# Trace-back stage: the exits table moved from the vector engine to gpsimd in four row slices, with its semaphores

A Trainium2 kernel in raw Bass, reviewed for correctness before it was run.

## The reference

~~~python
import numpy as np
import jax
import jax.numpy as jnp
def _softmax(x, axis=-1):
    return jax.nn.softmax(x, axis=axis)
def _gelu(x):
    return jax.nn.gelu(x, approximate=True)
def _silu(x):
    return jax.nn.silu(x)
def _sigmoid(x):
    return jax.nn.sigmoid(x)
def _layernorm(x, axis=-1, eps=1e-05):
    m = jnp.mean(x, axis=axis, keepdims=True)
    v = jnp.var(x, axis=axis, keepdims=True)
    return (x - m) / jnp.sqrt(v + eps)
def _scatter_add(tgt, idx, src, axis=0):
    return tgt.at[idx].add(src)
def _segment_sum(src, seg, n):
    return jax.ops.segment_sum(src, seg, n)
kernel_name = 'mk_decoder_preln_d1_seqx_r4_fa7541'
def setup_inputs(seed: int=0):
    np.random.seed(seed)
    _w = jnp.asarray
    def _rec_inputs():
        import jax
        import jax.numpy as jnp
        _rk = jax.random.key(seed)
        x = 6.313e-05 + 0.9998 * jax.random.normal(jax.random.fold_in(_rk, 1), (16, 256, 256), jnp.float32)
        _lenS = 256 - jax.random.randint(jax.random.fold_in(_rk, 7), (16,), 0, max(1, 256 // 4) + 1, jnp.int32)
        _lenS2 = 256 - jax.random.randint(jax.random.fold_in(_rk, 8), (16,), 0, max(1, 256 // 4) + 1, jnp.int32)
        _ctx_1024P = jax.random.normal(jax.random.fold_in(_rk, 11), (16, 16, 256), jnp.float32)
        _ctx_1024c = jax.random.dirichlet(jax.random.fold_in(_rk, 511), 0.3 * jnp.ones((16,), jnp.float32), (16, 256))
        _ctx_1024t = jnp.einsum('bsk,bkd->bsd', _ctx_1024c, _ctx_1024P)
        _ctx_1024t = _ctx_1024t * jax.lax.rsqrt(jnp.mean(jnp.square(_ctx_1024t)) + 1e-12) * 0.953939
        ctx_1024 = -0.000214406 + 1.00034 * (_ctx_1024t + 0.3 * jax.random.normal(jax.random.fold_in(_rk, 611), (16, 256, 256), jnp.float32))
        return (x, ctx_1024)
    x, ctx_1024 = _rec_inputs()
    def _L0_attn_setup():
        import jax, jax.numpy as jnp
        import numpy as np
        import math
        D_MODEL = 256
        STATE_DIM = 16
        DT_RANK = 64
        BATCH = 4
        SEQ_LEN = 256
        DT_MIN, DT_MAX = (0.001, 0.1)
        key = jax.random.key(seed)
        ks = jax.random.split(key, 6)
        x = jax.random.normal(ks[0], (BATCH, SEQ_LEN, D_MODEL), dtype=jnp.float32)
        A_log = jnp.log(jnp.broadcast_to(jnp.arange(1, STATE_DIM + 1, dtype=jnp.float32)[None, :], (D_MODEL, STATE_DIM)))
        W_delta = jax.random.uniform(ks[1], (D_MODEL, DT_RANK), minval=-1.0, maxval=1.0) * D_MODEL ** (-0.5)
        W_dt = jax.random.uniform(ks[2], (DT_RANK, D_MODEL), minval=-1.0, maxval=1.0) * DT_RANK ** (-0.5)
        b_dt = jax.random.uniform(ks[3], (D_MODEL,), minval=math.log(DT_MIN), maxval=math.log(DT_MAX))
        W_B = jax.random.uniform(ks[4], (D_MODEL, STATE_DIM), minval=-1.0, maxval=1.0) * D_MODEL ** (-0.5)
        W_C = jax.random.uniform(ks[5], (D_MODEL, STATE_DIM), minval=-1.0, maxval=1.0) * D_MODEL ** (-0.5)
        D = jnp.ones((D_MODEL,), dtype=jnp.float32)
        return {'x': x, 'A_log': A_log, 'W_delta': W_delta, 'W_dt': W_dt, 'b_dt': b_dt, 'W_B': W_B, 'W_C': W_C, 'D': D}
    _L0_attn_all = _L0_attn_setup()
    _L0_attn_in = {k: v for k, v in _L0_attn_all.items() if k in ('A_log', 'W_delta', 'W_dt', 'b_dt', 'W_B', 'W_C', 'D')}
    del _L0_attn_all
    def _L0_xattn_setup():
        import jax, jax.numpy as jnp
        import numpy as np
        from jax import lax
        BIG = jnp.float32(1e+30)
        def _pairwise_euclidean(a, b):
            aa = jnp.sum(a * a, axis=-1)[:, None]
            bb = jnp.sum(b * b, axis=-1)[None, :]
            ab = a @ b.T
            return jnp.sqrt(jnp.maximum(aa + bb - 2.0 * ab, 0.0))
        def _dtw_cost(D):
            row0 = jnp.cumsum(D[0])
            def row_step(prev_row, d_row):
                first = d_row[0] + prev_row[0]
                def col_step(left, inp):
                    d_ij, up, diag = inp
                    r = d_ij + jnp.minimum(jnp.minimum(up, left), diag)
                    return (r, r)
                _, rest = lax.scan(col_step, first, (d_row[1:], prev_row[1:], prev_row[:-1]))
                row = jnp.concatenate([first[None], rest])
                return (row, row)
            _, rows = lax.scan(row_step, row0, D[1:])
            return jnp.concatenate([row0[None], rows], axis=0)
        def _backtrack(R, T1, T2):
            L = T1 + T2 - 1
            def step(carry, _):
                i, j, done = carry
                valid = jnp.logical_not(done)
                cd = jnp.where((i > 0) & (j > 0), R[jnp.maximum(i - 1, 0), jnp.maximum(j - 1, 0)], BIG)
                cu = jnp.where(i > 0, R[jnp.maximum(i - 1, 0), j], BIG)
                cl = jnp.where(j > 0, R[i, jnp.maximum(j - 1, 0)], BIG)
                choice = jnp.argmin(jnp.stack([cd, cu, cl]))
                ni = jnp.where(choice <= 1, i - 1, i)
                nj = jnp.where((choice == 0) | (choice == 2), j - 1, j)
                at_origin = (i == 0) & (j == 0)
                ni = jnp.where(at_origin, 0, ni)
                nj = jnp.where(at_origin, 0, nj)
                return ((ni, nj, done | at_origin), (i, j, valid))
            init = (jnp.int32(T1 - 1), jnp.int32(T2 - 1), jnp.bool_(False))
            _, (i_idx, j_idx, valid) = lax.scan(step, init, None, length=L)
            return (i_idx, j_idx, valid)
        def _align_one(small, large):
            T_small, d = small.shape
            T_large = large.shape[0]
            D = _pairwise_euclidean(small, large)
            R = _dtw_cost(D)
            i_idx, j_idx, valid = _backtrack(R, T_small, T_large)
            contrib = small[i_idx] * valid[:, None].astype(small.dtype)
            expanded = jnp.zeros((T_large, d), dtype=small.dtype).at[j_idx].add(contrib)
            return expanded
        key = jax.random.key(seed)
        k1, k2 = jax.random.split(key)
        teacher = jax.random.normal(k1, (16, 100, 256), dtype=jnp.float32)
        student = jax.random.normal(k2, (16, 150, 256), dtype=jnp.float32)
        return {'teacher_features': teacher, 'student_features': student}
    _L0_xattn_all = _L0_xattn_setup()
    _L0_xattn_in = {k: v for k, v in _L0_xattn_all.items() if k in ()}
    del _L0_xattn_all
    def _L0_ffn_setup():
        import jax, jax.numpy as jnp
        import numpy as np
        NUM_EXPERTS = 64
        TOP_K = 2
        B, S, EMB, MLP = (4, 512, 256, 512)
        key = jax.random.key(seed)
        k1, k2, k3, k4, k5 = jax.random.split(key, 5)
        inputs = jax.random.normal(k1, (B, S, EMB), dtype=jnp.float32)
        gate_kernel = jax.random.normal(k2, (EMB, NUM_EXPERTS), dtype=jnp.float32) / np.sqrt(EMB)
        w0 = jax.random.normal(k3, (NUM_EXPERTS, EMB, MLP), dtype=jnp.float32) / np.sqrt(EMB)
        w1 = jax.random.normal(k4, (NUM_EXPERTS, EMB, MLP), dtype=jnp.float32) / np.sqrt(EMB)
        wo = jax.random.normal(k5, (NUM_EXPERTS, MLP, EMB), dtype=jnp.float32) / np.sqrt(MLP)
        return {'inputs': inputs, 'gate_kernel': gate_kernel, 'w0': w0, 'w1': w1, 'wo': wo}
    _L0_ffn_all = _L0_ffn_setup()
    _L0_ffn_in = {k: v for k, v in _L0_ffn_all.items() if k in ('gate_kernel', 'w0', 'w1', 'wo')}
    del _L0_ffn_all
    return {'x': x, 'ctx_1024': ctx_1024, 'L0_attn_A_log': _L0_attn_in['A_log'], 'L0_attn_W_delta': _L0_attn_in['W_delta'], 'L0_attn_W_dt': _L0_attn_in['W_dt'], 'L0_attn_b_dt': _L0_attn_in['b_dt'], 'L0_attn_W_B': _L0_attn_in['W_B'], 'L0_attn_W_C': _L0_attn_in['W_C'], 'L0_attn_D': _L0_attn_in['D'], 'L0_ffn_gate_kernel': _L0_ffn_in['gate_kernel'], 'L0_ffn_w0': _L0_ffn_in['w0'], 'L0_ffn_w1': _L0_ffn_in['w1'], 'L0_ffn_wo': _L0_ffn_in['wo']}
def reference(x, ctx_1024, L0_attn_A_log, L0_attn_W_delta, L0_attn_W_dt, L0_attn_b_dt, L0_attn_W_B, L0_attn_W_C, L0_attn_D, L0_ffn_gate_kernel, L0_ffn_w0, L0_ffn_w1, L0_ffn_wo):
    import jax
    import jax.numpy as jnp
    def _L0_attn_ref(x, A_log, W_delta, W_dt, b_dt, W_B, W_C, D):
        import jax, jax.numpy as jnp
        import numpy as np
        import math
        D_MODEL = 256
        STATE_DIM = 16
        DT_RANK = 64
        BATCH = 4
        SEQ_LEN = 256
        DT_MIN, DT_MAX = (0.001, 0.1)
        delta = jax.nn.softplus(jnp.einsum('bld,dr->blr', x, W_delta) @ W_dt + b_dt)
        Bm = jnp.einsum('bld,dn->bln', x, W_B)
        Cm = jnp.einsum('bld,dn->bln', x, W_C)
        A = -jnp.exp(A_log)
        dA = jnp.exp(delta[..., None] * A)
        dBx = delta[..., None] * Bm[:, :, None, :] * x[..., None]
        def step(h, inp):
            dA_t, dBx_t, C_t = inp
            h = dA_t * h + dBx_t
            y = jnp.einsum('bdn,bn->bd', h, C_t)
            return (h, y)
        h0 = jnp.zeros((x.shape[0], x.shape[2], A_log.shape[1]), dtype=x.dtype)
        _, ys = jax.lax.scan(step, h0, (dA.transpose(1, 0, 2, 3), dBx.transpose(1, 0, 2, 3), Cm.transpose(1, 0, 2)))
        return ys.transpose(1, 0, 2) + D * x
    def _L0_xattn_ref(teacher_features, student_features):
        import jax, jax.numpy as jnp
        import numpy as np
        from jax import lax
        BIG = jnp.float32(1e+30)
        def _pairwise_euclidean(a, b):
            aa = jnp.sum(a * a, axis=-1)[:, None]
            bb = jnp.sum(b * b, axis=-1)[None, :]
            ab = a @ b.T
            return jnp.sqrt(jnp.maximum(aa + bb - 2.0 * ab, 0.0))
        def _dtw_cost(D):
            row0 = jnp.cumsum(D[0])
            def row_step(prev_row, d_row):
                first = d_row[0] + prev_row[0]
                def col_step(left, inp):
                    d_ij, up, diag = inp
                    r = d_ij + jnp.minimum(jnp.minimum(up, left), diag)
                    return (r, r)
                _, rest = lax.scan(col_step, first, (d_row[1:], prev_row[1:], prev_row[:-1]))
                row = jnp.concatenate([first[None], rest])
                return (row, row)
            _, rows = lax.scan(row_step, row0, D[1:])
            return jnp.concatenate([row0[None], rows], axis=0)
        def _backtrack(R, T1, T2):
            L = T1 + T2 - 1
            def step(carry, _):
                i, j, done = carry
                valid = jnp.logical_not(done)
                cd = jnp.where((i > 0) & (j > 0), R[jnp.maximum(i - 1, 0), jnp.maximum(j - 1, 0)], BIG)
                cu = jnp.where(i > 0, R[jnp.maximum(i - 1, 0), j], BIG)
                cl = jnp.where(j > 0, R[i, jnp.maximum(j - 1, 0)], BIG)
                choice = jnp.argmin(jnp.stack([cd, cu, cl]))
                ni = jnp.where(choice <= 1, i - 1, i)
                nj = jnp.where((choice == 0) | (choice == 2), j - 1, j)
                at_origin = (i == 0) & (j == 0)
                ni = jnp.where(at_origin, 0, ni)
                nj = jnp.where(at_origin, 0, nj)
                return ((ni, nj, done | at_origin), (i, j, valid))
            init = (jnp.int32(T1 - 1), jnp.int32(T2 - 1), jnp.bool_(False))
            _, (i_idx, j_idx, valid) = lax.scan(step, init, None, length=L)
            return (i_idx, j_idx, valid)
        def _align_one(small, large):
            T_small, d = small.shape
            T_large = large.shape[0]
            D = _pairwise_euclidean(small, large)
            R = _dtw_cost(D)
            i_idx, j_idx, valid = _backtrack(R, T_small, T_large)
            contrib = small[i_idx] * valid[:, None].astype(small.dtype)
            expanded = jnp.zeros((T_large, d), dtype=small.dtype).at[j_idx].add(contrib)
            return expanded
        return jax.vmap(_align_one)(teacher_features, student_features)
    def _L0_ffn_ref(inputs, gate_kernel, w0, w1, wo):
        import jax, jax.numpy as jnp
        import numpy as np
        NUM_EXPERTS = 64
        TOP_K = 2
        B, S, EMB, MLP = (4, 512, 256, 512)
        b, s, e = inputs.shape
        x = inputs.reshape(b * s, e)
        gate_logits = jnp.einsum('te,ex->tx', x, gate_kernel)
        weights, selected = jax.lax.top_k(gate_logits, TOP_K)
        weights = jax.nn.softmax(weights.astype(jnp.float32), axis=-1)
        flat_experts = selected.reshape(-1)
        sort_idx = jnp.argsort(flat_experts)
        token_idx = sort_idx // TOP_K
        sorted_x = jnp.take(x, token_idx, axis=0)
        group_sizes = jnp.bincount(flat_experts, length=NUM_EXPERTS).astype(jnp.int32)
        h0 = jax.lax.ragged_dot(sorted_x, w0, group_sizes)
        h1 = jax.lax.ragged_dot(sorted_x, w1, group_sizes)
        inter = jax.nn.silu(h0) * h1
        out_sorted = jax.lax.ragged_dot(inter, wo, group_sizes)
        unsorted = jnp.take(out_sorted, jnp.argsort(sort_idx), axis=0)
        per_tok = unsorted.reshape(b * s, TOP_K, e)
        out = jnp.einsum('BKE,BK->BE', per_tok.astype(jnp.float32), weights)
        return out.reshape(b, s, e)
    x = x + _L0_attn_ref(_layernorm(x, axis=-1), L0_attn_A_log, L0_attn_W_delta, L0_attn_W_dt, L0_attn_b_dt, L0_attn_W_B, L0_attn_W_C, L0_attn_D)
    x = x + _L0_xattn_ref(ctx_1024, _layernorm(x, axis=-1))
    x = x + _L0_ffn_ref(_layernorm(x, axis=-1), L0_ffn_gate_kernel, L0_ffn_w0, L0_ffn_w1, L0_ffn_wo)
    return x
_drawn_inputs = setup_inputs
def setup_inputs(seed=0):
    import zlib
    import numpy as np
    out = dict(_drawn_inputs(seed))
    spreads = {'L0_attn_D': (1.0, 0.2)}
    factors = {}
    for name, (base, spread) in spreads.items():
        noise = np.random.default_rng([zlib.crc32(name.encode()), seed]).standard_normal(out[name].shape)
        drawn = base * np.exp(spread * noise) if base else spread * noise
        out[name] = jnp.asarray(drawn.astype(out[name].dtype))
    for name, factor in factors.items():
        out[name] = (out[name] * factor).astype(out[name].dtype)
    return out
~~~

## The kernel before

This version passed the check below.

Parts that the change does not touch are left out, as marked.

~~~python
from contextlib import ExitStack
import concourse.bass as bass
from concourse import mybir
ALU = mybir.AluOpType
ACT = mybir.ActivationFunctionType
AX_X = mybir.AxisListType.X
F32 = mybir.dt.float32
F16 = mybir.dt.float16
BF16 = mybir.dt.bfloat16
I32 = mybir.dt.int32
U32 = mybir.dt.uint32
P = 128
B, L, D = 16, 256, 256
N = 16
R = 64
E, F = 64, 512
DC = D // P
FC = F // P
TOK = B * L
TT = TOK // P
NP = B // 2
PT = 2 * L
PTT = PT // P
EPS = 1e-5
BIG = 1e30
DIRS = 2
ROWS = L // DIRS
SEG = 4
SW = L // SEG
LAG = 3
STEPS = ROWS + LAG * (SEG - 1)
BLK = 4
BR = ROWS // BLK
HALF = SEG * B
assert DIRS * SEG * B == P and DIRS * BLK * B == P
WRING = 4
UNROLL = 16
MT = E + 2 * TOK // P
SPAN = 2 * MT
# ... lines 40 to 48 left out
START = 2
# ... lines 50 to 94 left out
def states(K):
    nc, sem = K.nc, K.sem
    BRING = CRING = 4
    URING, HRING, RING = 4, 3, 2
    with ExitStack() as c:
        sb = lambda name, shape, dt=F32: c.enter_context(nc.sbuf_tensor(name, shape, dt))
        ps = lambda name, shape: c.enter_context(nc.psum_tensor(name, shape, F32))
# ... lines 102 to 155 left out
        w_in, a_in, a_exp, a_ok = sem("w_in"), sem("a_in"), sem("a_exp"), sem("a_ok")
        raw, set_up, da0, diag_ok = sem("st_raw"), sem("st_set_up"), sem("st_da0"), sem("st_diag_ok")
        x_in = [sem(f"x_in{g}") for g in range(NP)]
        parts, mean_ok, logs, rough_ok, fine, scale_ok = (
# ... lines 160 to 182 left out
        tile = lambda p, t: K.x[:, p * PTT + t, :]
        over_chunks = lambda x: x.rearrange("p (c t) -> p c t", c=1).broadcast_to([P, DC, PT])
        by_batch = lambda x: x.rearrange("p (b l) -> p b l", b=2)[:, :, 1:L]
        @block.sync
        def _(sp):
# ... lines 188 to 200 left out
            def load_b(k):
# ... lines 202 to 204 left out
                if k >= BRING:
                    sp.wait_ge(u_ok, k - BRING + 1)
                sp.dma_start(b_sb[k % BRING], K.bc_dram[p, n:n + 1, :].broadcast_to([P, PT])
                             ).then_inc(b_in[k % BRING], 16)
            def load_c(k):
                p, n = divmod(k, N)
                if k >= CRING:
                    sp.wait_ge(c_ok, k - CRING + 1)
                sp.dma_start(c_sb[k % CRING], K.bc_dram[p, N + n:N + n + 1, :].broadcast_to([P, PT])
                             ).then_inc(c_in[k % CRING], 16)
            def store_dist(p):
# ... lines 216 to 218 left out
            def load_wave(p, z, s):
                rows = slice(None, None, -1) if z else slice(0, ROWS)
                at = z * HALF + s * B + 2 * p
                if z == 0 and s == 0:
                    sp.wait_ge(stored[p % 2], p // 2 * 16 + 16)
                sp.dma_start(K.wave[at:at + 2, s * LAG * SW:(s * LAG + ROWS) * SW].rearrange("b (i j) -> b i j", j=SW),
                             K.dist_dram[2 * p:2 * p + 2, z, rows, s * SW:(s + 1) * SW]).then_inc(K.wave_in, 16)
            for p in range(NP):
                load_x(p)
# ... lines 228 to 232 left out
            for k in range(2):
                load_c(k)
            sp.wait_ge(set_up, 1)
            for p, n in slots:
                k = p * N + n
# ... lines 238 to 247 left out
                if 4 <= n < 12 and real(p - 2):
                    load_wave(p - 2, (n - 4) // SEG, (n - 4) % SEG)
            store_dist(NP - 1)
            for s in range(SEG):
                load_wave(NP - 1, 0, s)
            sp.wait_ge(K.wave_in, 16 * DIRS * SEG * NP)
        @block.gpsimd
        def _(pool):
# ... lines 256 to 259 left out
            nc.gpsimd.affine_select(out=K.ident[:, :], in_=K.ident[:, :], compare_op=ALU.not_equal, fill=1.0, base=0,
                                    pattern=[[-1, P]], channel_multiplier=1).then_inc(raw, 1)
            nc.gpsimd.memset(K.wave[:, :], 0.0).then_inc(set_up, 1)
            wave_constants(K, pool, constants)
            def soft(p):
# ... lines 265 to 351 left out
        def _(dve):
# ... lines 353 to 385 left out
            def add_y(p, h):
                dve.wait_ge(y_tr, p * 2 + h + 1)
                rows = K.x[:, p * PTT + h * 2:p * PTT + h * 2 + 2, :]
                nc.vector.tensor_tensor(rows, rows, w_ps[1 - h][:, :].rearrange("p (t d) -> p t d", d=D),
                                        ALU.add).then_inc(x_ok, 1)
            def mean_d(p):
# ... lines 392 to 424 left out
        def _(act):
# ... lines 426 to 551 left out
            def take_d(p, h):
# ... lines 553 to 558 left out
                for t in range(2 * h, 2 * h + 2):
                    at = slice(t % 2 * L, (t % 2 + 1) * L)
                    row = w_ps[1 - h][:, at]
                    if t % DIRS == 1:
# ... lines 563 to 630 left out
            take_d(p, 1)
            act.wait_ge(set_up, 1)
            act.wait_ge(stored[p % 2], p // 2 * 16 + 16)
            for s in range(SEG):
                at = HALF + s * B + 2 * p
                act.dma_start(K.wave[at:at + 2, s * LAG * SW:(s * LAG + ROWS) * SW].rearrange("b (i j) -> b i j", j=SW),
                              K.dist_dram[2 * p:2 * p + 2, 1, slice(None, None, -1), s * SW:(s + 1) * SW]
                              ).then_inc(K.wave_in, 16)
        @block.tensor
        def _(pe):
# ... lines 641 to 704 left out
            def products(p, h):
                pe.wait_ge(st_ok, p * 2 + 2)
                if h == 0:
                    pe.wait_ge(ct_ok, p * 2 + 2)
                    pe.wait_ge(sq2_ok, p + 1)
                of_batch = slice(h * L, (h + 1) * L)
                for t in range(2 * h, 2 * h + 2):
                    at = slice(t % 2 * L, (t % 2 + 1) * L)
                    for c_ in range(DC):
                        nc.tensor.matmul(w_ps[1 - h][:, at], ct_sb[:, c_, t * P:(t + 1) * P], st_sb[:, c_, of_batch],
# ... lines 715 to 775 left out
def wave(K):
    nc, sem = K.nc, K.sem
    with ExitStack() as c:
        sb = lambda name, shape, dt=F32: c.enter_context(nc.sbuf_tensor(name, shape, dt))
        r = sb("wv_r", [P, STEPS + 1 + LAG, SW + 1])
        MR, CG = 8, 4
        ROOTS = 8
        m_sb = sb("wv_m", [P, MR, SW])
        code = sb("wv_code", [P, STEPS, 2, SW], F16)
        e_ps = [c.enter_context(nc.psum_tensor(f"wv_e{i}", [P, 512], F32)) for i in range(4)]
        f_ps = c.enter_context(nc.psum_tensor("wv_f", [P, 512], F32))
        b_ps = c.enter_context(nc.psum_tensor("wv_b", [P, 512], F32))
        pick = sb("wv_pick", [P, DIRS * SEG, P])
        minus = sb("wv_minus", [P, 1 + L])
        col = sb("wv_col", [P, L])
# ... lines 791 to 794 left out
        MEETING = 12 + DIRS * SEG
# ... lines 796 to 813 left out
        def _(pool):
# ... lines 815 to 833 left out
            did(nc.gpsimd.iota(col[:, :], [[1, L]], base=0, channel_multiplier=0, allow_small_or_imprecise_dtypes=True))
            for k in range(DIRS * SEG):
                did(nc.gpsimd.tensor_copy(pick[:, k, :].rearrange("p (a b) -> p a b", b=B),
                                          K.ident[:, k * B:(k + 1) * B].rearrange("p (a b) -> p a b", a=1).broadcast_to(
                                              [P, P // B, B])))
        @block.sync
        def _(sp):
            for k in range(BLK):
                for s in range(SEG):
                    t0 = k * BR + s * LAG
                    sp.wait_ge(code_ok, 2 * ((t0 + BR + CG - 1) // CG))
                    for z in range(DIRS):
                        to, at = z * HALF + k * B, z * HALF + s * B
                        sp.dma_start(K.codes[to:to + B, s, :, :, :].rearrange("p i a j -> p (i a j)"),
                                     code[at:at + B, t0:t0 + BR, :, :].rearrange("p i a j -> p (i a j)")
                                     ).then_inc(K.code_in, 16)
            sp.wait_ge(K.code_in, 16 * BLK * SEG * DIRS)
        @block.vector
        def _(dve):
# ... lines 853 to 855 left out
            def code_left(g):
                t0, t1 = g * CG, min((g + 1) * CG, STEPS)
                at = t0 % MR
                nc.vector.tensor_tensor(code[:, t0:t1, 0, :], r[:, t0 + 1:t1 + 1, 0:SW], m_sb[:, at:at + t1 - t0, :],
                                        ALU.is_ge).then_inc(code_ok, 1)
            def code_up(g):
                t0, t1 = g * CG, min((g + 1) * CG, STEPS)
                nc.vector.tensor_tensor(code[:, t0:t1, 1, :], r[:, t0:t1, 1:SW + 1], r[:, t0:t1, 0:SW],
                                        ALU.is_lt).then_inc(code_ok, 1)
            for t in range(STEPS):
# ... lines 866 to 868 left out
                if t:
                    dve.wait_ge(r_ok, t)
                nc.vector.tensor_tensor(m_sb[:, t % MR, :], r[:, t, 0:SW], r[:, t, 1:SW + 1], ALU.min
                                        ).then_inc(m_ok, 1)
                dve.wait_ge(m_ok, t + 2)
                first_left = K.first[:, :] if t == 0 else r[:, t + 1, 0:1]
                nc.vector.tensor_tensor_scan(r[:, t + 1, 1:SW + 1], m_sb[:, t % MR, :],
                                             K.wave[:, t * SW:(t + 1) * SW], first_left, ALU.min,
                                             ALU.add).then_inc(r_ok, 1)
                if t >= CG and t % CG == 0:
# ... lines 879 to 890 left out
            dve.wait_ge(meeting, MEETING)
            dve.wait_ge(turned, 1)
            did(nc.vector.tensor_tensor(best[:, :], minus[:, 1:1 + L], minus[:, 0:L], ALU.max))
            did(nc.vector.tensor_tensor(diag[:, :], minus[:, 0:L], minus[:, 1:1 + L], ALU.is_ge))
            dve.wait_ge(closing, 1)
            did(nc.vector.tensor_tensor(total[:, :], best[:, :], f_ps[:, L - 1::-1], ALU.subtract))
            dve.wait_ge(closing, n[0])
            did(nc.vector.max(top[:, :], total[:, :]))
            dve.wait_ge(closing, n[0])
            did(nc.vector.max_index(top_at[:, :], top[:, :], total[:, :]))
            dve.wait_ge(closing, n[0])
            did(nc.vector.tensor_copy(meet[:, :], top_at[:, 0:1]))
            dve.wait_ge(closing, n[0])
            did(nc.vector.scalar_tensor_tensor(out=total[:, :], in0=col[:, :], scalar=meet[:, :], in1=diag[:, :],
                                               op0=ALU.is_equal, op1=ALU.mult, accum_out=turn[:, :]))
            did(nc.vector.tensor_scalar(guess[:, :], sign[:, :], meet[:, :], base[:, :], ALU.mult, ALU.add))
            dve.wait_ge(closing, n[0])
            did(nc.vector.scalar_tensor_tensor(out=K.entry0[:, :], in0=back[:, :], scalar=turn[:, :], in1=guess[:, :],
                                               op0=ALU.mult, op1=ALU.add))
            dve.wait_ge(closing, n[0])
        @block.scalar
        def _(act):
            def root(n):
                cols = slice(n * ROOTS * SW, min((n + 1) * ROOTS, STEPS) * SW)
                nc.scalar.activation(K.wave[:, cols], K.wave[:, cols], ACT.Sqrt).then_inc(roots, 1)
            root(0)
            root(1)
            for t in range(STEPS):
                if t % ROOTS == 0 and t + 2 * ROOTS < STEPS:
                    root(t // ROOTS + 2)
                act.wait_ge(e_mm, t + 1)
                nc.scalar.activation(r[:, t + LAG + 1, 0:1], e_ps[t % 4][:, 0:1], ACT.Identity,
                                     bias=K.edge_big[:, :]).then_inc(edge_ok, 1)
            act.wait_ge(met, SEG)
            nc.scalar.activation(minus[:, 1:1 + L], b_ps[:, 0:L], ACT.Copy, scale=-1.0).then_inc(turned, 1)
        @block.tensor
        def _(pe):
            for t in range(STEPS):
                pe.wait_ge(edge_ok, t + 1)
                pe.wait_ge(r_ok, t + 1)
                nc.tensor.matmul(e_ps[t % 4][:, 0:1], K.shift[:, :], r[:, t + 1, SW:SW + 1], start=True,
                                 stop=True).then_inc(e_mm, 1)
                s, late = divmod(t - (ROWS - 1), LAG)
                if s >= 0 and late == 0:
                    if s == 0:
                        pe.wait_ge(meeting, MEETING)
                    for z, into in ((0, f_ps), (1, b_ps)):
                        m = nc.tensor.matmul(into[:, s * SW:(s + 1) * SW], pick[:, z * SEG + s, :],
                                             r[:, t + 1, 1:SW + 1], start=True, stop=True)
                    m.then_inc(met, 1)
def trace_back(K):
    nc, sem = K.nc, K.sem
    with ExitStack() as c:
        sb = lambda name, shape, dt=F32: c.enter_context(nc.sbuf_tensor(name, shape, dt))
        up = sb("tb_up", [P, BR, L], F16)
        exits = sb("tb_exits", [P, BR, L], F16)
        col_up = sb("tb_col_up", [P, L], F16)
        col_dg = sb("tb_col_dg", [P, L], F16)
        col = sb("tb_col", [P, L], F16)
        maps = [sb(f"tb_map{i}", [P, 2 + L], F16) for i in range(2)]
        cand = [sb(f"tb_cand{i}", [P, L], F16) for i in range(2)]
        within = [sb(f"tb_within{i}", [P, L], F16) for i in range(2)]
        junk = [sb(f"tb_junk{i}", [P, L], F16) for i in range(2)]
        entry = sb("tb_entry", [P, 1])
        found = sb("tb_found", [P, 1])
        twice = sb("tb_twice", [P, 1])
        ex = sb("tb_ex", [P, BR])
        ex_i = sb("tb_ex_i", [P, BR], I32)
        hi_i = sb("tb_hi_i", [P, BR], I32)
        lo_i = sb("tb_lo_i", [P, BR], I32)
        hi = sb("tb_hi", [P, BR])
        lo = sb("tb_lo", [P, BR])
        shift = sb("tb_shift", [P, P])
        s_ps = c.enter_context(nc.psum_tensor("tb_s", [P, 512], F32))
        hi_ps = c.enter_context(nc.psum_tensor("tb_hi_ps", [P, 512], F32))
        lo_ps = c.enter_context(nc.psum_tensor("tb_lo_ps", [P, 512], F32))
        raw, set_up = sem("tb_raw"), sem("tb_set_up")
        cx_in = sem("tb_cx_in")
        st = sem("tb_steps")
        codes_free = sem("tb_codes_free")
        gathered = sem("tb_gathered")
        shifted = sem("tb_shifted")
        turned = sem("tb_turned")
        spread = sem("tb_spread")
        block = c.enter_context(nc.Block())
        @block.sync
        def _(sp):
            sp.wait_ge(codes_free, 1)
            for p in range(NP):
                sp.dma_start(K.cx[:, p * PTT:(p + 1) * PTT, :],
                             K.ctx_dram[2 * p:2 * p + 2, :, :].rearrange("b (h p) d -> p (b h) d", p=P)
                             ).then_inc(cx_in, 16)
            sp.wait_ge(cx_in, 16 * NP)
        @block.gpsimd
        def _(pool):
            nc.gpsimd.memset(shift[:, :], 0.0).then_inc(raw, 1)
            pool.wait_ge(raw, 1)
            nc.gpsimd.affine_select(out=shift[:, :], in_=shift[:, :], compare_op=ALU.not_equal, fill=1.0, base=-B,
                                    pattern=[[-1, P]], channel_multiplier=1).then_inc(raw, 1)
            nc.gpsimd.iota(col[:, :], [[1, L]], base=0, channel_multiplier=0,
                           allow_small_or_imprecise_dtypes=True).then_inc(set_up, 1)
            nc.gpsimd.iota(col_up[:, :], [[2, L]], base=0, channel_multiplier=0,
                           allow_small_or_imprecise_dtypes=True).then_inc(set_up, 1)
            nc.gpsimd.iota(col_dg[:, :], [[2, L]], base=-1, channel_multiplier=0,
                           allow_small_or_imprecise_dtypes=True).then_inc(set_up, 1)
            nc.gpsimd.iota(maps[1][:, :], [[1, L + 2]], base=-2, channel_multiplier=0,
                           allow_small_or_imprecise_dtypes=True).then_inc(set_up, 1)
            nc.gpsimd.memset(maps[0][:, 0:2], 0.0).then_inc(set_up, 1)
            pool.wait_ge(raw, 2)
            nc.gpsimd.memset(shift[:, HALF - B:HALF], 0.0).then_inc(set_up, 1)
        @block.vector
        def _(dve):
            n = [0]
            def did(ins):
                n[0] += 1
                ins.then_inc(st, 1)
                return n[0]
            by_row = lambda a: K.codes[:, :, :, a, :].rearrange("p s i j -> p i s j")
            view = lambda x: x[:, :, :].rearrange("p i (s j) -> p i s j", j=SW)
            one_row = lambda x: x[:, :].rearrange("p (s j) -> p s j", j=SW)
            leaves = lambda i: K.codes[:, :, i, 0, :]
            bc = lambda x: x[:, :].rearrange("p (a j) -> p a j", a=1).broadcast_to([P, BR, L])
            dve.wait_ge(set_up, 6)
            did(nc.vector.tensor_tensor(view(up), by_row(1), by_row(0), ALU.mult))
            for i in range(BR):
                old, new = maps[(i + 1) % 2], maps[i % 2]
                dve.wait_ge(st, n[0])
                did(nc.vector.tensor_tensor(cand[0][:, :], up[:, i, :], old[:, 2:2 + L], ALU.mult))
                did(nc.vector.tensor_tensor(one_row(cand[1]), leaves(i),
                                            old[:, 1:1 + L].rearrange("p (s j) -> p s j", j=SW), ALU.mult))
                dve.wait_ge(st, n[0])
                did(nc.vector.tensor_tensor_scan(new[:, 2:2 + L], cand[0][:, :], cand[1][:, :], 0.0, ALU.max,
                                                 ALU.max))
            last = maps[(BR - 1) % 2]
            did(nc.vector.tensor_tensor(view(exits), by_row(0),
                                        col_dg[:, :].rearrange("p (a s j) -> p a s j", a=1, j=SW).broadcast_to(
                                            [P, BR, SEG, SW]), ALU.mult))
            dve.wait_ge(st, n[0])
            dve.sem_inc(codes_free, 1)
            did(nc.vector.tensor_tensor(exits[:, :, :], exits[:, :, :], up[:, :, :], ALU.add))
            did(nc.vector.tensor_copy(entry[:, :], K.entry0[:, :]))
            for k in range(BLK - 1):
                dve.wait_ge(st, n[0])
                nc.vector.scalar_tensor_tensor(out=junk[0][:, :], in0=col[:, :], scalar=entry[:, :],
                                               in1=last[:, 2:2 + L], op0=ALU.is_equal, op1=ALU.mult,
                                               accum_out=found[:, :]).then_inc(gathered, 1)
                dve.wait_ge(shifted, k + 1)
                did(nc.vector.tensor_tensor(entry[:, :], s_ps[:, 0:1], K.entry0[:, :], ALU.add))
            dve.wait_ge(st, n[0])
            did(nc.vector.tensor_scalar(twice[:, :], entry[:, :], 2.0, None, ALU.mult))
            for i in reversed(range(BR)):
                dve.wait_ge(st, n[0])
                below = twice[:, :] if i == BR - 1 else ex[:, i + 1:i + 2]
                did(nc.vector.tensor_scalar(within[i % 2][:, :], col_up[:, :], below, None, ALU.is_le))
                dve.wait_ge(st, n[0])
                did(nc.vector.tensor_tensor_reduce(out=junk[i % 2][:, :], in0=within[i % 2][:, :], in1=exits[:, i, :],
                                                   scale=1.0, scalar=0.0, op0=ALU.mult, op1=ALU.max,
                                                   accum_out=ex[:, i:i + 1]))
            dve.wait_ge(st, n[0])
            did(nc.vector.tensor_copy(ex_i[:, :], ex[:, :]))
            dve.wait_ge(st, n[0])
            did(nc.vector.tensor_scalar(hi_i[:, :], ex_i[:, :], 1, None, ALU.arith_shift_right))
            did(nc.vector.tensor_scalar(lo_i[:, :], ex[:, :], 1.0, None, ALU.add))
            dve.wait_ge(st, n[0])
            did(nc.vector.tensor_scalar(ex_i[:, :], lo_i[:, :], 1, None, ALU.arith_shift_right))
            forward, backward = slice(0, HALF), slice(HALF, P)
            def flipped(out, src):
                return nc.vector.tensor_scalar(out, src, -1.0, float(L - 1), ALU.mult, ALU.add)
            did(nc.vector.tensor_copy(hi[forward, 0:BR - 1], hi_i[forward, 1:BR]))
            did(nc.vector.tensor_copy(hi[forward, BR - 1:BR], entry[forward, :]))
            did(flipped(lo[backward, BR - 1:0:-1], hi_i[backward, 1:BR]))
            did(flipped(lo[backward, 0:1], entry[backward, :]))
            dve.wait_ge(st, n[0])
            did(nc.vector.tensor_copy(lo[forward, :], ex_i[forward, :]))
            flipped(hi[backward, ::-1], ex_i[backward, :]).then_inc(gathered, 1)
            dve.wait_ge(turned, 2)
            for z in range(DIRS):
                for k in range(BLK):
                    q = k if z == 0 else BLK - 1 - k
                    at = slice((z * BLK + k) * B, (z * BLK + k + 1) * B)
                    m = nc.vector.tensor_copy(K.hi[q * BR:(q + 1) * BR, z, :], hi_ps[0:BR, at])
                    m = nc.vector.tensor_copy(K.lo[q * BR:(q + 1) * BR, z, :], lo_ps[0:BR, at])
            m.then_inc(spread, 1)
        @block.tensor
        def _(pe):
            pe.wait_ge(set_up, 6)
            for k in range(BLK - 1):
                pe.wait_ge(gathered, k + 1)
                nc.tensor.matmul(s_ps[:, 0:1], shift[:, :], found[:, :], start=True, stop=True).then_inc(shifted, 1)
            pe.wait_ge(gathered, BLK)
            nc.tensor.transpose(hi_ps[0:BR, 0:P], hi[:, :], K.ident[:, :]).then_inc(turned, 1)
            nc.tensor.transpose(lo_ps[0:BR, 0:P], lo[:, :], K.ident[:, :]).then_inc(turned, 1)
def expand(K):
    nc, sem = K.nc, K.sem
    with ExitStack() as c:
        sb = lambda name, shape, dt=F32: c.enter_context(nc.sbuf_tensor(name, shape, dt))
        ps = lambda name, shape: c.enter_context(nc.psum_tensor(name, shape, F32))
        col = sb("ex_col", [P, L])
        right = [sb(f"ex_right{u}", [P, 2, L]) for u in range(2)]
        left = [sb(f"ex_left{u}", [P, 2, L]) for u in range(2)]
        hi1 = sb("ex_hi1", [P, 2, B])
        lo1 = sb("ex_lo1", [P, 2, B])
        on = [sb(f"ex_on{u}", [P, 2, L]) for u in range(2)]
        stats = sb("ex_stats", [P, TT, 6])
        mv = sb("ex_mv", [P, TT, 2])
        var = sb("ex_var", [P, TT])
        rstd = sb("ex_rstd", [P, TT])
        nmr = sb("ex_nmr", [P, TT])
        xn = [sb(f"ex_xn{u}", [P, 2, D]) for u in range(4)]
        xt = [sb(f"ex_xt{u}", [P, DC, L]) for u in range(2)]
        logits = [sb(f"ex_logits{u}", [P, 2, E]) for u in range(2)]
        most = [sb(f"ex_most{u}", [P, 2, 8]) for u in range(2)]
        most_at = [sb(f"ex_most_at{u}", [P, 2, 8], U32) for u in range(2)]
        e_ps = [ps(f"ex_e{u}", [P, 2, D]) for u in range(2)]
        xt_ps = [ps(f"ex_xt_ps{u}", [P, DC, L]) for u in range(2)]
        l_ps = [ps(f"ex_l{u}", [P, 4, P]) for u in range(2)]
        col_ok = sem("ex_col_ok")
        ends_ok = sem("ex_ends_ok")
        sides = sem("ex_sides")
        both = sem("ex_both")
        mask = sem("ex_mask")
        e_mm, x_ok = sem("ex_e_mm"), sem("ex_x_ok")
        part = sem("ex_part")
        stt = sem("ex_stats_ok")
        root = sem("ex_root")
        xn_ok, t_ok, xt_ok, l_mm, l_ok = (sem("ex_" + x) for x in ("xn_ok", "t_ok", "xt_ok", "l_mm", "l_ok"))
        top = sem("ex_top")
        kept = sem("ex_kept")
        xn_out = [sem(f"ex_xn_out{u}") for u in range(4)]
        block = c.enter_context(nc.Block())
        tile = lambda buf, t: buf[:, bass.ds(t, 1), :].rearrange("p a d -> p (a d)")
# ... lines 1122 to 1148 left out
        def _(dve):
# ... lines 1150 to 1157 left out
            def add(b, u):
                rows = K.x[:, bass.ds(b * 2, 2), :]
                dve.wait_ge(e_mm, after(b))
                settle(dve)
                nc.vector.tensor_tensor(rows, rows, e_ps[u][:, :, :], ALU.add).then_inc(x_ok, 1)
                dve.wait_ge(x_ok, after(b))
                settle(dve)
# ... lines 1165 to 1291 left out
def route(K):
    nc, sem = K.nc, K.sem
    MG = 8
    groups = 2 * TT // MG
    with ExitStack() as c:
        sb = lambda name, shape, dt=F32: c.enter_context(nc.sbuf_tensor(name, shape, dt))
        ps = lambda name, shape: c.enter_context(nc.psum_tensor(name, shape, F32))
# ... lines 1299 to 1311 left out
        count = sb("ro_count", [P, E], I32)
        up = sb("ro_up", [P, E], I32)
        tiles = sb("ro_tiles", [P, E])
        one = sb("ro_one", [P, E])
# ... lines 1316 to 1329 left out
        GE = E // 4
        rank_ps = [ps(f"ro_rank{g}", [P, GE, TT]) for g in range(4)]
        count_ps = ps("ro_count_ps", [P, 512])
        table_ps = ps("ro_table", [P, 512])
        set_up, raw = sem("ro_set_up"), sem("ro_raw")
        st = sem("ro_steps")
        sums = sem("ro_sums")
# ... lines 1337 to 1345 left out
        def _(pool):
            nc.gpsimd.memset(later[:, :], 0.0).then_inc(raw, 1)
            nc.gpsimd.memset(ones[:, :], 1.0).then_inc(set_up, 1)
            nc.gpsimd.memset(one[:, :], 1.0).then_inc(set_up, 1)
            nc.gpsimd.iota(expert[:, :], [[1, E]], base=0, channel_multiplier=0,
                           allow_small_or_imprecise_dtypes=True).then_inc(set_up, 1)
            nc.gpsimd.iota(place[:, :], [[1, MT + 1]], base=0, channel_multiplier=0,
                           allow_small_or_imprecise_dtypes=True).then_inc(set_up, 1)
            nc.gpsimd.iota(token[:, :, :], [[TOK, 2], [P, TT]], base=-2 * TOK, channel_multiplier=1,
                           allow_small_or_imprecise_dtypes=True).then_inc(set_up, 1)
            nc.gpsimd.iota(empty[:, :], [[1, 1]], base=2 * TOK, channel_multiplier=1,
                           allow_small_or_imprecise_dtypes=True).then_inc(set_up, 1)
            nc.gpsimd.memset(going[:, :, :], 1.0).then_inc(raw, 1)
            pool.wait_ge(raw, 2)
            nc.gpsimd.memset(going[:, :, 0:1], 0.0).then_inc(set_up, 1)
            nc.gpsimd.affine_select(out=later[:, :], in_=later[:, :], compare_op=ALU.is_gt, fill=-1.0, base=0,
                                    pattern=[[1, P]], channel_multiplier=-1).then_inc(set_up, 1)
            pool.wait_ge(entry_ok, 1)
            for k in range(groups):
# ... lines 1365 to 1368 left out
                nc.gpsimd.tensor_tensor(entered[k % 2][:, :, :], at_hi[k % 2][:, :, :],
                                        value.broadcast_to([P, MG, MT + 1]), ALU.mult).then_inc(entered_ok, 1)
        @block.scalar
        def _(act):
# ... lines 1373 to 1375 left out
        def _(dve):
            n = [0]
            def did(ins):
                n[0] += 1
                ins.then_inc(st, 1)
                return ins
            dve.wait_ge(set_up, 8)
            nc.vector.tensor_tensor(gap[:, :], K.top[:, 1, :], K.top[:, 0, :], ALU.subtract).then_inc(gap_ok, 1)
            over_tiles = lambda x, n: x.rearrange("p (e a) -> p e a", a=1).broadcast_to([P, n, TT])
            for i in range(2):
                did(nc.vector.tensor_tensor(hot[i][:, :, :], over_tiles(expert[:, :], E),
                                            K.top_at[:, i:i + 1, :].broadcast_to([P, E, TT]), ALU.is_equal))
            dve.wait_ge(st, n[0])
            did(nc.vector.tensor_tensor(chosen[:, :, :], hot[0][:, :, :], hot[1][:, :, :], ALU.add))
# ... lines 1390 to 1401 left out
            dve.wait_ge(st, n[0])
            did(nc.vector.tensor_scalar(up[:, :], count[:, :], P.bit_length() - 1, None, ALU.arith_shift_right))
            dve.wait_ge(st, n[0])
            did(nc.vector.tensor_scalar(tiles[:, :], up[:, :], 1.0, None, ALU.max))
            dve.wait_ge(st, n[0])
            did(nc.vector.tensor_tensor_scan(ends[:, :], one[:, :], tiles[:, :], 0.0, ALU.mult, ALU.add))
# ... lines 1408 to 1437 left out
            dve.wait_ge(st, n[0])
            marks_of = lambda x, k, n: x[:, k * MG:(k + 1) * MG].rearrange("p (k a) -> p k a", a=1).broadcast_to(
                [P, MG, n])
            places = lambda n: place[:, 0:n].rearrange("p (a j) -> p a j", a=1).broadcast_to([P, MG, n])
            dve.sem_inc(entry_ok, 1)
            for k in range(groups):
# ... lines 1444 to 1456 left out
        def _(pe):
            pe.wait_ge(set_up, 8)
            pe.wait_ge(sums, 1)
            nc.tensor.matmul(count_ps[:, 0:E], ones[:, :], upto[:, :, TT - 1:TT].rearrange("p e a -> p (e a)"),
                             start=True, stop=True)
            for g in range(4):
                es = slice(g * GE, (g + 1) * GE)
                nc.tensor.matmul(rank_ps[g][:, :, :], ones[:, :], upto[:, es, :], start=True, stop=False)
                m = nc.tensor.matmul(rank_ps[g][:, :, :], later[:, :], chosen[:, es, :], start=False, stop=True)
# ... lines 1466 to 1477 left out
def experts(K):
    nc, sem = K.nc, K.sem
    with ExitStack() as c:
        sb = lambda name, shape, dt=F32: c.enter_context(nc.sbuf_tensor(name, shape, dt))
        ps = lambda name, shape: c.enter_context(nc.psum_tensor(name, shape, F32))
# ... lines 1483 to 1543 left out
        def _(pe):
            pe.sem_inc(down_mm, FC)
            pe.sem_inc(turned, 1)
            def turn(g):
# ... lines 1548 to 1550 left out
                m.then_inc(turned, 1)
            def up(g, r, m):
                pe.wait_ge(inter_ok, g * FC + (m + 1))
                for i in range(2):
# ... lines 1555 to 1565 left out
            with pe.Fori(0, E // UNROLL) as q:
                next_span = span(pe, q * UNROLL)
                for i in range(UNROLL):
# ... lines 1569 to 1572 left out
                    with pe.Fori(first, end) as g:
                        pe.wait_ge(xt_ok, g + 1)
                        up(g, r, 0)
                        up(g, r, 1)
                        if i + 1 < UNROLL:
                            next_span = span(pe, q * UNROLL + i + 1)
                        up(g, r, 2)
                        down(g, r, 0)
                        up(g, r, 3)
                        down(g, r, 1)
                        turn(g + 1)
# ... lines 1584 to 1620 left out
def combine(K):
    nc, sem = K.nc, K.sem
    RING, G = 4, 4
    with ExitStack() as c:
        got = [[c.enter_context(nc.sbuf_tensor(f"co_got{u}_{i}", [P, G, D], F32)) for i in range(2)]
# ... lines 1626 to 1629 left out
        block = c.enter_context(nc.Block())
        rows = lambda k, first=0: bass.ds(first + k * G * P, G * P)
        @block.sync
        def _(sp):
            for k in range(TT // G):
                if k >= RING:
                    sp.wait_ge(added, (k - RING + 1) * 2 * G)
                for i in range(2):
                    sp.dma_start(got[k % RING][i][:, :, :],
                                 K.outs_dram[rows(k, i * TOK), :].rearrange("(t p) d -> p t d", p=P)
                                 ).then_inc(got_in[k % RING], 16)
        @block.vector
# ... lines 1642 to 1654 left out
        def _(act):
            for k in range(TT // G):
                act.wait_ge(added, (k + 1) * 2 * G)
                act.dma_start(K.out_dram[rows(k), :].rearrange("(t p) d -> p t d", p=P),
                              K.x[:, k * G:(k + 1) * G, :]).then_inc(out, 16)
            act.wait_ge(out, TT // G * 16)
def build(nc, x, ctx_in, a_log, w_delta, w_dt, b_dt, w_b, w_c, d_skip, gate, w0, w1, wo, out):
    K = Chip()
    K.nc = nc
    with ExitStack() as ctx:
        K.ctx = ctx
        sb = lambda name, shape, dt=F32: ctx.enter_context(nc.sbuf_tensor(name, shape, dt))
        K.sem = lambda name: ctx.enter_context(nc.semaphore(name))
        K.dist_dram = nc.dram_tensor("dist", (B, DIRS, ROWS, L), F32, kind="Internal").ap()
        K.bc_dram = nc.dram_tensor("bc", (NP, 2 * N, PT), F32, kind="Internal").ap()
        K.xn_dram = nc.dram_tensor("xn", (TOK, D), F32, kind="Internal").ap()
        K.outs_dram = nc.dram_tensor("outs", (2 * TOK + P, D), F32, kind="Internal").ap()
# ... lines 1672 to 1682 left out
        K.entry0 = sb("entry0", [P, 1])
        K.codes = sb("codes", [P, SEG, BR, 2, SW], F16)
        K.cx = K.codes[:, :, :, :, :].rearrange("p s i a j -> p (s i a j)").bitcast(F32).rearrange(
            "p (t d) -> p t d", d=D)
        with ExitStack() as c_wave:
            K.wave = c_wave.enter_context(nc.sbuf_tensor("wave", [P, STEPS * SW], F32))
            sb1 = lambda name, shape, dt=F32: c_wave.enter_context(nc.sbuf_tensor(name, shape, dt))
# ... lines 1690 to 1695 left out
        sb3 = lambda name, shape, dt=F32: ctx.enter_context(nc.sbuf_tensor(name, shape, dt))
# ... lines 1697 to 1707 left out
_INS = ['x', 'ctx_1024', 'L0_attn_A_log', 'L0_attn_W_delta', 'L0_attn_W_dt', 'L0_attn_b_dt', 'L0_attn_W_B',
        'L0_attn_W_C', 'L0_attn_D', 'L0_ffn_gate_kernel', 'L0_ffn_w0', 'L0_ffn_w1', 'L0_ffn_wo']
_OUTS = [((B, L, D), 'float32')]
def kernel(**inputs):
# ... lines 1712 to 1717 left out
    for name in _INS:
        a = _np.ascontiguousarray(inputs[name])
        arrays[f"in_{name}_dram"] = a
        args.append(nc.dram_tensor(f"in_{name}_dram", a.shape, _mybir.dt.from_np(a.dtype), kind="ExternalInput").ap())
    for i, (shape, dtype) in enumerate(_OUTS):
        dt = _mybir.dt.from_np(_np.dtype(dtype))
        args.append(nc.dram_tensor(f"out_{i}_dram", shape, dt, kind="ExternalOutput").ap())
# ... lines 1725 to 1729 left out
~~~

## The change

The trace-back builds `exits` from the step codes with two full-size vector instructions that sit on the vector engine's long serial path. This version gives both to the otherwise idle gpsimd engine, in `QS = 4` slices of eight rows, so that they run beside the scans over `maps`. The vector engine waits for the finished table only before the backward walk. The context load that reuses the bytes of `K.codes` now waits until both engines have finished reading them.

~~~diff
--- before.py
+++ after.py
@@ -967,16 +967,18 @@
         raw, set_up = sem("tb_raw"), sem("tb_set_up")
         cx_in = sem("tb_cx_in")
         st = sem("tb_steps")
         codes_free = sem("tb_codes_free")
+        exits_ok = sem("tb_exits_ok")
+        QS = 4
         gathered = sem("tb_gathered")
         shifted = sem("tb_shifted")
         turned = sem("tb_turned")
         spread = sem("tb_spread")
         block = c.enter_context(nc.Block())
         @block.sync
         def _(sp):
-            sp.wait_ge(codes_free, 1)
+            sp.wait_ge(codes_free, QS + 1)
             for p in range(NP):
                 sp.dma_start(K.cx[:, p * PTT:(p + 1) * PTT, :],
                              K.ctx_dram[2 * p:2 * p + 2, :, :].rearrange("b (h p) d -> p (b h) d", p=P)
                              ).then_inc(cx_in, 16)
@@ -997,8 +999,22 @@
                            allow_small_or_imprecise_dtypes=True).then_inc(set_up, 1)
             nc.gpsimd.memset(maps[0][:, 0:2], 0.0).then_inc(set_up, 1)
             pool.wait_ge(raw, 2)
             nc.gpsimd.memset(shift[:, HALF - B:HALF], 0.0).then_inc(set_up, 1)
+            by_row = lambda a, rows: K.codes[:, :, rows, a, :].rearrange("p s i j -> p i s j")
+            view = lambda x, rows: x[:, rows, :].rearrange("p i (s j) -> p i s j", j=SW)
+            pool.wait_ge(set_up, 6)
+            for k in range(QS):
+                rows = slice(k * BR // QS, (k + 1) * BR // QS)
+                nc.gpsimd.tensor_tensor(view(exits, rows), by_row(0, rows),
+                                        col_dg[:, :].rearrange("p (a s j) -> p a s j", a=1, j=SW).broadcast_to(
+                                            [P, BR // QS, SEG, SW]), ALU.mult).then_inc(codes_free, 1)
+            pool.wait_ge(st, 1)
+            for k in range(QS):
+                rows = slice(k * BR // QS, (k + 1) * BR // QS)
+                pool.wait_ge(codes_free, k + 1)
+                nc.gpsimd.tensor_tensor(exits[:, rows, :], exits[:, rows, :], up[:, rows, :],
+                                        ALU.add).then_inc(exits_ok, 1)
         @block.vector
         def _(dve):
             n = [0]
             def did(ins):
@@ -1021,14 +1037,10 @@
                 dve.wait_ge(st, n[0])
                 did(nc.vector.tensor_tensor_scan(new[:, 2:2 + L], cand[0][:, :], cand[1][:, :], 0.0, ALU.max,
                                                  ALU.max))
             last = maps[(BR - 1) % 2]
-            did(nc.vector.tensor_tensor(view(exits), by_row(0),
-                                        col_dg[:, :].rearrange("p (a s j) -> p a s j", a=1, j=SW).broadcast_to(
-                                            [P, BR, SEG, SW]), ALU.mult))
             dve.wait_ge(st, n[0])
             dve.sem_inc(codes_free, 1)
-            did(nc.vector.tensor_tensor(exits[:, :, :], exits[:, :, :], up[:, :, :], ALU.add))
             did(nc.vector.tensor_copy(entry[:, :], K.entry0[:, :]))
             for k in range(BLK - 1):
                 dve.wait_ge(st, n[0])
                 nc.vector.scalar_tensor_tensor(out=junk[0][:, :], in0=col[:, :], scalar=entry[:, :],
@@ -1037,8 +1049,9 @@
                 dve.wait_ge(shifted, k + 1)
                 did(nc.vector.tensor_tensor(entry[:, :], s_ps[:, 0:1], K.entry0[:, :], ALU.add))
             dve.wait_ge(st, n[0])
             did(nc.vector.tensor_scalar(twice[:, :], entry[:, :], 2.0, None, ALU.mult))
+            dve.wait_ge(exits_ok, QS)
             for i in reversed(range(BR)):
                 dve.wait_ge(st, n[0])
                 below = twice[:, :] if i == BR - 1 else ex[:, i + 1:i + 2]
                 did(nc.vector.tensor_scalar(within[i % 2][:, :], col_up[:, :], below, None, ALU.is_le))
~~~

## The check

The check is the build for the chip, then a run in the instruction-level simulator with its race detector on. The run must end, and the outputs must be finite and agree with the reference within bounds. The ways it can end:

A. it passes
B. a data race: two accesses to the same memory (SBUF, PSUM or DRAM) that nothing orders, a PSUM bank conflict among them
C. a semaphore race: a wait that different increments can meet, or an increment or clear that is not ordered with a wait and can change what the wait sees
D. deadlock or hang: instructions wait on each other for ever, whether the build finds the cycle, the simulator stops, or the run times out
E. NaN or inf turns up in an output or on the way
F. wrong values: finite, but they differ from the reference by more than the check allows
G. a read of memory that was never written or still holds another tile's data, or an access out of bounds
H. the build refuses the kernel: no space, an operand or instruction that the hardware rules do not allow, or a check of the builder such as low-precision accumulation
I. the chip stops the program with an error

## The review, before the run

**Semaphore `codes_free` (highest risk).** It now has two incrementing engines. Pool adds four through the multiplies' `.then_inc(codes_free, 1)`. The vector engine adds one through `dve.sem_inc(codes_free, 1)` after its last scan. There are two kinds of wait.

- `sp.wait_ge(codes_free, QS + 1)` asks for 5, and 4 + 1 = 5. Every increment is needed, so the order of arrival does not matter. Both readers of `K.codes` are finished before `K.cx` is loaded over it. Safe.
- `pool.wait_ge(codes_free, k + 1)` asks for 1, 2, 3 and 4. It is meant to say that multiply `k` has landed in `exits` before the add reads that slice. The value `k + 1` can be made of `k + 1` Pool increments, or of `k` Pool increments plus the vector engine's one. In the second case multiply `k` may still be writing when add `k` reads.

Does anything order the vector increment after those Pool waits? Before its `sem_inc` the vector engine waits only on `set_up` and `st`. The first comes from Pool before the multiplies, and the second is its own. `dve.wait_ge(exits_ok, QS)` comes later in program order. In the other direction, `pool.wait_ge(st, 1)` covers only the `up` product. The increment and the four waits are therefore unordered.

By time the intended order is likely. The four multiplies take 2048 elements each, about 4.4 µs at 2.6 cycles per element, so about 18 µs in all. The vector chain is one 8192-element product plus 32 rounds of three dependent instructions, several tens of microseconds. That is an argument from speed, not an ordering. A detector that asks which increments may satisfy a wait should object even if the values come out right.

Program order does not rescue the add. The Trainium skill's VectorE and GPSIMD pages treat a wait as what makes a result visible to a later instruction. The code takes the same view by waiting between the two Pool passes.

**`exits`.** Pool writes it, then reads and rewrites it. The vector engine reads it after `exits_ok` reaches 4, which has only Pool's four adds as increments. That side is safe.

**`up`.** The vector engine writes it in its first `did`. Pool reads it after `pool.wait_ge(st, 1)`. Only the vector engine increments `st`, in order, so 1 means exactly that product. Later accesses are reads on both engines.

**`col_dg`.** `pool.wait_ge(set_up, 6)` matches six Pool increments: four iotas and two memsets. Safe.

**`K.codes`.** It was filled in the wave stage, whose sync engine waits for the whole of `K.code_in`. The vector engine waits on `st` after the last scan before its `sem_inc`, which covers every `leaves(i)` read.

**Count of `st`.** Two `did` calls are gone, and the waits use `n[0]`, so they follow. The wait before the gather still covers `last` and `entry`.

**Shapes.** `BR = 32`, so each slice has 8 rows. Output, codes and the broadcast are all `[P, 8, 4, 64]`, three free dimensions as before. The four slices cover rows 0 to 31 once. `by_row` and `view` are redefined locally for Pool with a `rows` argument, while the vector engine keeps its own.

**Engine rules and numerics.** All Pool operands are in SBUF. Every value is an integer of at most about 511, exact in fp16.

**Deadlock.** Pool waits on the first vector instruction and on itself. The vector engine then waits on Pool. No cycle.

**Space.** No new tensors and one more semaphore.

The place that deserves the least trust is `pool.wait_ge(codes_free, k + 1)`, because it shares its counter with the vector engine's unordered `sem_inc`.

Chances: A 0.23, B 0.06, C 0.66, D 0.01, E 0.005, F 0.01, G 0.005, H 0.015, I 0.005.

Forecast: C.

## The result

The version failed with a semaphore race.

~~~text
SemaphoreRace: DVE (I-7254) increments semaphore 192:tb_codes_free from 4 to 5 and is not ordered after Pool (I-7082)'s wait for it >= 1, which can be met by Pool (I-7076) (incremented it to 1) and also by this update: on hardware the wait may pass after either.
~~~

## The repair

A later version passed the same check. Against the failing version:

~~~diff
--- before.py
+++ after.py
@@ -962,28 +962,29 @@
         lo = sb("tb_lo", [P, BR])
         shift = sb("tb_shift", [P, P])
         s_ps = c.enter_context(nc.psum_tensor("tb_s", [P, 512], F32))
         hi_ps = c.enter_context(nc.psum_tensor("tb_hi_ps", [P, 512], F32))
         lo_ps = c.enter_context(nc.psum_tensor("tb_lo_ps", [P, 512], F32))
         raw, set_up = sem("tb_raw"), sem("tb_set_up")
         cx_in = sem("tb_cx_in")
         st = sem("tb_steps")
         codes_free = sem("tb_codes_free")
-        exits_ok = sem("tb_exits_ok")
+        exits_ok, mapped = sem("tb_exits_ok"), sem("tb_mapped")
         QS = 4
         gathered = sem("tb_gathered")
         shifted = sem("tb_shifted")
         turned = sem("tb_turned")
         spread = sem("tb_spread")
         block = c.enter_context(nc.Block())
         @block.sync
         def _(sp):
-            sp.wait_ge(codes_free, QS + 1)
+            sp.wait_ge(codes_free, QS)
+            sp.wait_ge(mapped, 1)
             for p in range(NP):
                 sp.dma_start(K.cx[:, p * PTT:(p + 1) * PTT, :],
                              K.ctx_dram[2 * p:2 * p + 2, :, :].rearrange("b (h p) d -> p (b h) d", p=P)
                              ).then_inc(cx_in, 16)
             sp.wait_ge(cx_in, 16 * NP)
         @block.gpsimd
         def _(pool):
             nc.gpsimd.memset(shift[:, :], 0.0).then_inc(raw, 1)
             pool.wait_ge(raw, 1)
@@ -1033,19 +1034,19 @@
                 dve.wait_ge(st, n[0])
                 did(nc.vector.tensor_tensor(cand[0][:, :], up[:, i, :], old[:, 2:2 + L], ALU.mult))
                 did(nc.vector.tensor_tensor(one_row(cand[1]), leaves(i),
                                             old[:, 1:1 + L].rearrange("p (s j) -> p s j", j=SW), ALU.mult))
                 dve.wait_ge(st, n[0])
                 did(nc.vector.tensor_tensor_scan(new[:, 2:2 + L], cand[0][:, :], cand[1][:, :], 0.0, ALU.max,
                                                  ALU.max))
             last = maps[(BR - 1) % 2]
             dve.wait_ge(st, n[0])
-            dve.sem_inc(codes_free, 1)
+            dve.sem_inc(mapped, 1)
             did(nc.vector.tensor_copy(entry[:, :], K.entry0[:, :]))
             for k in range(BLK - 1):
                 dve.wait_ge(st, n[0])
                 nc.vector.scalar_tensor_tensor(out=junk[0][:, :], in0=col[:, :], scalar=entry[:, :],
                                                in1=last[:, 2:2 + L], op0=ALU.is_equal, op1=ALU.mult,
                                                accum_out=found[:, :]).then_inc(gathered, 1)
                 dve.wait_ge(shifted, k + 1)
                 did(nc.vector.tensor_tensor(entry[:, :], s_ps[:, 0:1], K.entry0[:, :], ALU.add))
             dve.wait_ge(st, n[0])
~~~

## Which parts matter

Each of these was run through the same check:

- only the part of the repair at lines 971 to 971 (from `exits_ok = sem("tb_exits_ok")`) of the failing version: failed with a semaphore race, as before
- the repair without its part at lines 980 to 980 (from `sp.wait_ge(codes_free, QS + 1)`) of the failing version: deadlocked ("DeadlockException: Deadlock detected! / simulate(): machine quiescent with 5 timeline(s) still parked — deadlock: /   core 0 I-7052: parked on SemWait { wait: SyncWait { sync_type: semaphore, id: 192, ant_name: Some("tb_codes_free"), wait_mode: sem_ge_imm, wait_value: Some(5), wait_reg: None }, receive_overhead_ns: 0 }")
- the repair without its part at lines 1042 to 1042 (from `dve.sem_inc(codes_free, 1)`) of the failing version: failed with a semaphore race, as before

## Why

In the failing version one semaphore carries two meanings. Pool adds to `codes_free` once after each of its four multiplies, through `ALU.mult).then_inc(codes_free, 1)`. The vector engine adds one more through `dve.sem_inc(codes_free, 1)`, after its scans over `maps`.

The sync engine's `sp.wait_ge(codes_free, QS + 1)` asks for 5. Five increments exist in all, so that wait needs every one of them and cannot be met early.

Pool's second loop waits on the same counter with `pool.wait_ge(codes_free, k + 1)`, that is for 1, 2, 3 and 4. There the value does not say who raised it. At k = 0 the wait for 1 is met by the first multiply, or by the vector engine's increment alone. At any later k it is met by k + 1 multiplies, or by k multiplies and the vector engine's increment.

Nothing holds the vector engine's increment back until those waits have passed. Before it, that engine waits on `set_up`, which Pool has filled before the multiplies, and on its own `st`. Its `dve.wait_ge(exits_ok, QS)` stands later in the code. `pool.wait_ge(st, 1)` orders Pool only after the `up` product.

The message says this for the first wait. Pool's I-7082 waits for 1, and I-7076, the multiply at k = 0, raised the counter to 1. The update by the vector engine's I-7254 could have met the wait too. The text "from 4 to 5" shows that in the simulated run all four Pool increments came first. The run took the intended order, and the objection is that nothing enforces it. Only the first wait is reported; by the same arithmetic the waits for 2, 3 and 4 are open too.

The repair gives the vector engine's event its own semaphore.
- `dve.sem_inc(mapped, 1)` takes the foreign increment off `codes_free`, and this removes the fault. The repair without this part failed with the semaphore race as before.
- `sp.wait_ge(codes_free, QS)` with `sp.wait_ge(mapped, 1)` adjusts the other waiter. Only Pool's four multiplies still raise `codes_free`, so a wait for 5 can never be met. The repair without this part deadlocked. The waiter is the sync engine at its opening `sp.wait_ge(codes_free, QS + 1)`. The fifth increment stood after the scan loop in the vector block and now goes to `mapped`, so no instruction is left that could release the waiter. The tool counts five parked timelines and prints one.
- The declaration of `mapped` only makes the other two parts possible. Alone it left the race as it was.

This cures the ambiguity and does not merely silence the check. `codes_free` now has one incrementing engine whose increments come in code order, so the value k + 1 means that multiply k is done. The context load still waits for both readers of `K.codes`. `exits_ok`, `QS` and the slicing have no part in the fault and are unchanged.

The runs do not settle whether an early pass would have changed a value, since the simulated order was the intended one.

## On a chip

Harm on a chip is possible only if the vector engine's increment comes before the end of a multiply that a Pool wait is meant to cover, and the order in the simulated run ("from 4 to 5") suggests that this is unlikely. Even then it is not settled: the Trainium skill's "GPSIMD Engine Reference" says that each core keeps its own 16 partitions and warns of stale reads where a different core wrote the data, while here each add reads the same partitions that its multiply wrote. Nothing shown says whether a core's own earlier write is always visible to it without the wait.

## The review in hindsight

The forecast and the cause were right. The deciding step was "The value `k + 1` can be made of `k + 1` Pool increments, or of `k` Pool increments plus the vector engine's one", followed by the search for anything that orders the vector increment after the Pool waits. The review also kept the likely order in time apart from an enforced one, and the message's "from 4 to 5" bears that out. It rightly cleared the sync engine's wait for 5, which needs every increment.

One flaw: the pages named in support of "Program order does not rescue the add" do not settle it for this case. The VectorE page speaks of VectorE, and the GPSIMD page's warning concerns a read of partitions that a different core wrote, while multiply and add here cover the same partitions slice by slice. Three Pool instructions also stand between multiply k and add k. The claim was not needed for the verdict, which rests on the counter alone.

## What to carry to other kernels

When work moves to another engine and an existing semaphore gains a second incrementing engine, write down for every wait which sets of increments can make up its value. A wait for the full total needs every increment; a wait for a smaller value may be met by different sets, so check what orders the other engine's increment against it. Where different sets can meet such a smaller wait and nothing orders the other engine's increment against it, give each engine's event its own semaphore, and in the same edit lower every wait that counted the removed increment and add a wait on the new semaphore wherever that event is still needed. A wait left at the old total can hang, as it did here; a lowered wait without the new one drops an ordering. A simulated run in the intended order is no defence, since the race detector asks what enforces that order.
